# A change to a kernel

A Trainium2 kernel in raw Bass. Each change is traced through the code before it is run; then its result is given, and at the end why.

## The inputs

The reference program's inputs, by name, type and shape:

~~~text
x: float32 [6250, 128]
src: int32 [100000]
dst: int32 [100000]
edge_attr_128: float32 [100000, 128]
edge_attr_16: float32 [100000, 16]
edge_weight: float32 [100000]
L0_gnn_Wm1: float32 [306, 128]
L0_gnn_bm1: float32 [128]
L0_gnn_Wm2: float32 [128, 128]
L0_gnn_bm2: float32 [128]
L0_gnn_Wm3: float32 [128, 128]
L0_gnn_bm3: float32 [128]
L0_gnn_Wu1: float32 [256, 128]
L0_gnn_bu1: float32 [128]
L0_gnn_Wu2: float32 [128, 128]
L0_gnn_bu2: float32 [128]
L0_gnn_Wi1: float32 [128, 128]
L0_gnn_bi1: float32 [128]
L0_gnn_Wi2: float32 [128, 128]
L0_gnn_bi2: float32 [128]
L1_gnn_att_w: float32 [1, 384]
L1_gnn_att_b: float32 [1]
~~~

## The kernel

This version passes the check below. Parts that the changes do not touch are left out, as marked.

~~~python
import math
N, E, H = 6250, 100000, 128
P = 128
NB = 49
NP = NB * P
ME = 512
M = 196
LASTB = E - ME
DUP = M * ME - E
TR = 6400
K = 4
RAD = 50
GRP = 4
W = 78
TOP = NP - W
FULL = NB - 1
NE, NGP, NOD = 8, 6, 4
NRD, NVAL, NQW = 6, 3, 4
NWN, NO2, NPR = 4, 4, 2
NCT, NCO, NCP = 7, 6, 3
RC = H + 3
GROUPS = ((62, 6, 504, 408), (51, 5, 404, 324), (39, 4, 296, 232), (27, 3, 188, 148), (17, 2, 104, 80))
NG = len(GROUPS)
FIRST = [sum(q[0] for q in GROUPS[:i]) for i in range(NG)]
LAST = [sum(q[0] for q in GROUPS[:i + 1]) - 1 for i in range(NG)]
CAP = [q[1] * P for q in GROUPS]
FILL = 4
NCST = 264
STAGE = 9400
def edge0(m):
    return min(m * ME, LASTB)
def group_of(m):
    return next(i for i in range(NG) if m <= LAST[i])
def make_units():
    out = []
    for g, (_, k, _, _) in enumerate(GROUPS):
        nb = min(3, 6 // k)
        out += [(g, b, min(nb, NB - b), 0, k) for b in range(0, NB, nb)]
    return out
def make_nodes():
    done = [min(M, math.ceil(math.sqrt(2 * P * (j + 1) / N) * E / ME) + 2) for j in range(NPAIR - 2)] + [M, M]
    tick = []
    for k in done:
        tick.append(max(k + 8, tick[-1] + 5) if tick else k + 8)
    return done, tick
NPAIR = 25
NDONE, NTICK = make_nodes()
PAIRS = [list(range(2 * j, min(2 * j + 2, NB))) for j in range(NPAIR)]
EARLY = 14
BATCH = ((0, 2 * EARLY), (2 * EARLY, NB))
FIRSTB = NTICK[EARLY - 1] + 5
FIRSTB += FIRSTB + EARLY + 7 in NTICK
R0 = M - 6
LASTT = NTICK[-1] + 5
RL = LASTT - R0
RE = RL - 2
FREE, NFREE = 896, 20
C1 = LAST[0] + 1
NEARLY = C1
NQ, NM = P - W, N // (P - W)
NLK = 4
assert NQ * NM == N and NM < P
def limits():
    low = [2 * P * sum(1 for k in NDONE[:-2] if k <= m) for m in range(M)]
    high = [FREE - W if m < NFREE else 2 * EARLY * P - W if m < NEARLY else TOP for m in range(M)]
    return low, high
UNITS = make_units()
NU = len(UNITS)
N0 = sum(1 for q in UNITS if q[0] == 0)
SKIP = 3
def make_ticks():
    ticks = {}
    first = 0
    for g in range(NG):
        n = sum(1 for q in UNITS if q[0] == g) + (SKIP if g == 0 else 0)
        if g < NG - 1:
            a = max(LAST[g] + 7, RL + (BATCH[1][1] - BATCH[1][0] + 1) // 2 + 13)
            d = LAST[g + 1] + 7 - a
            for j in range(n):
                ticks.setdefault(a + j * d // n, []).append(first + j)
        else:
            ticks.setdefault(M + 5, []).extend(range(first, first + n + 2))
        first += n
    return ticks
def unit_at(k):
    u = k if k < N0 else k - SKIP if k >= N0 + SKIP else NU
    return u if u < NU else None
UTICK = make_ticks()
def make_fills():
    out = []
    for g, (_, k, mn, mnl) in enumerate(GROUPS):
        for r in range(mn, k * P, 28):
            out.append((g, 0, FULL, r, min(r + 28, k * P)))
        out.append((g, FULL, NB, mnl, k * P))
    return out
FILLS = make_fills()
USED = {"z0": 2, "zx": 1, "z1": 1, "brow": 48, "cst": 16, "risrc": 64, "ridst": 64, "ld": 224, "c0": 1, "c1": 5,
        "b3": 48, "r0": 12, "rt": 8, "r1": 8, "r2": 12, "xt": 13, "xtc": 13, "r3": 8, "bsr": 1, "relrow": 3, "rd": 64, "rb": 1,
        "rel": 2, "flag": 1, "c2": 5, "wt": 2, "c3": 1, "wready": 1, "pp": 13, "pv": 13, "qp": 13, "qv": 13, "tp": 208, "tq": 208,
        "acc0": 2, "lim": 16}
class Eng:
    def __init__(self, e, met=(), base=()):
        self.e, self.met, self.base = e, dict(met), dict(base)
    def wait_ge(self, sem, value):
        if value > 0:
            value += self.base.get(sem.name, 0)
        if self.met.get(sem.name, 0) < value:
            self.e.wait_ge(sem, value)
            self.met[sem.name] = value
class Region:
    def __init__(self, t, size):
        self.t, self.size, self.off = t, size, 0
    def take(self, shape, dt, words):
        assert self.off + words <= self.size
        v = self.t[:, self.off:self.off + words]
        self.off += words
        if dt is not None:
            v = v.bitcast(dt)
        if len(shape) == 2:
            v = v.rearrange("p (a b) -> p a b", a=shape[0])
        if len(shape) == 3:
            v = v.rearrange("p (a b c) -> p a b c", a=shape[0], b=shape[1])
        return v
PRO = ("z0", "zx", "z1", "brow", "cst", "risrc", "ridst", "ld", "c0", "c1", "b3", "r0", "rt", "r1", "r2", "xt", "xtc",
       "r3", "bsr", "relrow", "rd", "rb", "rel", "flag", "c2", "wt", "c3", "wready", "pp", "pv", "qp", "qv", "tp", "tq",
       "acc0", "lim") + tuple(f"pt{i}" for i in range(6))
LAYER = (tuple(f"rb{i}" for i in range(3)) + tuple(f"qw{i}" for i in range(NQW)) + tuple(f"gp{i}" for i in range(NGP))
         + tuple(f"wb{i}" for i in range(4))
         + ("rsq", "rad", "oh", "od", "otd", "cnt", "h1p", "h1", "h2p", "h2", "w", "acch", "zacch", "rks", "rk", "rkm", "rkr",
            "rkt", "idx", "idxe", "tot", "totd", "pat", "zf", "ok", "self"))
NODES = ("n0", "nz", "nu", "n1", "nt", "n2", "nr", "n3", "nx", "mvs", "dv", "ac", "chain", "rstd", "xn", "sq", "dots",
         "abt", "abc", "abw")
ROWS = (tuple(f"ea{i}" for i in range(NE)) + tuple(f"sc{i}" for i in range(NE)) + tuple(f"wn{i}" for i in range(NWN))
        + ("odr", "bwp", "dm", "lb", "rp", "acce", "zacc"))
REST = tuple(f"ct{i}" for i in range(NCT)) + ("abb", "coh", "apc", "cpr", "cas", "clg", "csg", "cmm", "cev", "fd", "f0", "f1", "f2", "r",
                                            "f5", "f6", "out")
GENERAL = ("gat", "sc0", "sc1", "sc2", "sc3", "ix", "tz", "wb", "rsq", "rad", "h1p", "h1", "h2p", "h2", "oh", "ohp", "oht", "selp",
           "sel", "rp", "rs", "idx", "ea", "dot", "cnt", "tl", "np", "ht", "z1p", "z1", "u", "ut", "uc", "z2", "r",
           "y", "xy", "hs", "dv", "ac", "chain", "abp", "mkp", "lg", "at", "oha", "smm", "f", "out", "x", "xt", "xtc", "z")
def gnn_kernel(nc, A, out):
    import concourse.bass as bass
    from concourse import mybir
    from contextlib import ExitStack
    f32, bf16, i32 = mybir.dt.float32, mybir.dt.bfloat16, mybir.dt.int32
    ALU, ACT, AX = mybir.AluOpType, mybir.ActivationFunctionType, mybir.AxisListType
    V, S, T, G, SP = nc.vector, nc.scalar, nc.tensor, nc.gpsimd, nc.sync
    COEFF = -0.5 / (10.0 / 49.0) ** 2
    ctx = ExitStack()
    with ctx:
        def sb(name, shape, dt=f32):
            return ctx.enter_context(nc.sbuf_tensor(name, shape, dt))
        def dr(name, shape, dt=f32):
            return nc.dram_tensor(name, shape, dt, kind="Internal").ap()
        def region(name, size):
            return Region(sb(name, [P, size]), size)
        def take(reg, shape, dt=f32):
            n = 1
            for k in shape:
                n *= k
            return reg.take(shape, None if dt == f32 else dt, n // 2 if dt == bf16 else n)
        s = {n: ctx.enter_context(nc.semaphore(n)) for n in PRO + LAYER + NODES + ROWS + REST}
        g = dict(zip(GENERAL, [s[n] for n in REST] + [s[n] for n in PRO if n in USED and n not in ("ld", "b3", "lim")]))
        banks = [ctx.enter_context(nc.psum_tensor(f"bank{i}", [P, 512], f32)) for i in range(8)]
        rx, rt, ra = region("rx", 6400), region("rt", NP), region("ra", NB * (H + 2) + NP)
# ... lines 165 to 206 left out
        ring = region("ring", 17408)
# ... lines 208 to 225 left out
        ones1 = take(ra, [1])
        assert ra.off <= NB * (H + 2) + FREE + NGP * 4 * H
        ra.off = NB * (H + 2) + FREE + NGP * 4 * H
        relrow, qrow = [take(ra, [2, ME], bf16) for _ in range(2)]
        stp = [take(ring, [4, H]) for _ in range(13)]
# ... lines 231 to 233 left out
        ring.off = STAGE
        stq = [take(ring, [4, H]) for _ in range(13)]
        ring.off = 0
        SETS = (("s", "src", 0), ("d", "dst", 1))
        SPANS = ((P, 0), (M - P, P))
        def doubled(t):
            return t[:, 0:DUP // P, M - 1], t[0:DUP % P, DUP // P:DUP // P + 1, M - 1]
        LOADED = ((wm3, A["L0_gnn_Wm3"]),
# ... lines 242 to 252 left out
        LASTROWS = ((0, 96), (96, N - FULL * P))
# ... lines 254 to 257 left out
            def index_rows(name, u):
                for e0, n, p0, j in ((0, P, 0, 0), (P * ME, 64, 0, 1), ((P + 64) * ME, 3, 64, 1), (LASTB, 1, 67, 1)):
                    SP.dma_start(rows[p0:p0 + n, u, j, :], A[name][e0:e0 + n * ME].rearrange(
                        "(m e) -> m e", e=ME)).then_inc(s["ri" + name], 16)
# ... lines 262 to 299 left out
        LD, RI = 14 * 16, 4 * 16
        PT = 16
        def tables_done(e):
            e.wait_ge(s["tp"], 13 * 16)
            e.wait_ge(s["tq"], 13 * 16)
# ... lines 305 to 502 left out
            def __init__(self, e, sem, n=0):
                self.e, self.sem, self.n = e, sem, n
            def then(self, i):
                i.then_inc(self.sem, 1)
                self.n += 1
                self.e.wait_ge(self.sem, self.n)
        def rstd_act(e, x, kd, o, c0=0, c1=NB):
            e.wait_ge(x["dv"], kd + 1)
            S.activation(o[:, c0:c1], o[:, c0:c1], ACT.Sqrt).then_inc(x["ac"], 1)
        def rstd_start(x, o, c0=0, c1=NB):
            V.tensor_scalar(o[:, c0:c1], mv[:, c0:c1, 1], 1e-5, None, ALU.add).then_inc(x["dv"], 1)
        def rstd_end(e, x, c, ka, o, c0=0, c1=NB):
            e.wait_ge(x["ac"], ka + 1)
            c.then(V.reciprocal(o[:, c0:c1], o[:, c0:c1]))
        def rstd_dve(e, x, c, ka, o):
            rstd_start(x, o)
            rstd_end(e, x, c, ka, o)
        def log_scale_root(e, x, kd, c0=0, c1=NB):
            e.wait_ge(x["dv"], kd + 1)
            S.activation(nb[2][:, c0:c1], nb[1][:, c0:c1], ACT.Sqrt).then_inc(x["ac"], 1)
        def log_scale_logs(e, x, kd, c0=0, c1=NB):
            e.wait_ge(x["dv"], kd + 2)
            S.activation(nb[5][:, c0:c1], nb[4][:, c0:c1], ACT.Ln, bias=1.0)
            S.activation(nb[6][:, c0:c1], nb[4][:, c0:c1], ACT.Ln, scale=-1.0, bias=1.0).then_inc(x["ac"], 1)
        def log_scale_act(e, x, kd):
            log_scale_root(e, x, kd)
            log_scale_logs(e, x, kd)
        def log_scale_first(x, c0=0, c1=NB):
            V.tensor_scalar(nb[1][:, c0:c1], nb[1][:, c0:c1], 1e-30, None, ALU.max).then_inc(x["dv"], 1)
        def log_scale_second(e, x, ka, c0=0, c1=NB):
            e.wait_ge(x["ac"], ka + 1)
            V.tensor_scalar(nb[4][:, c0:c1], nb[2][:, c0:c1], 0.9999998807907104, None, ALU.min).then_inc(x["dv"], 1)
# ... lines 535 to 556 left out
        def log_scale_dve(e, x, c, ka, split):
            log_scale_first(x)
            log_scale_second(e, x, ka)
            log_scale_last(e, x, c, ka, split)
        def image_scale_act(e, x, kd, ka, c0=0, c1=NB):
            e.wait_ge(x["dv"], kd + 1)
            S.activation(nb[2][:, c0:c1], nb[1][:, c0:c1], ACT.Sqrt).then_inc(x["ac"], 1)
            e.wait_ge(x["ac"], ka + 1)
            S.activation(nb[4][:, c0:c1], nb[2][:, c0:c1], ACT.Tanh).then_inc(x["ac"], 1)
        def image_scale_first(x, c0=0, c1=NB):
            V.tensor_scalar(nb[1][:, c0:c1], nb[1][:, c0:c1], 1e-30, None, ALU.max).then_inc(x["dv"], 1)
        def image_scale_last(e, x, c, ka, c0=0, c1=NB):
            n2, n4, n5 = (nb[k][:, c0:c1] for k in (2, 4, 5))
            e.wait_ge(x["ac"], ka + 2)
            c.then(V.reciprocal(n5, n2))
            c.then(V.tensor_tensor(n5, n5, n4, ALU.mult))
            c.then(V.tensor_scalar(n4, n4, 1e-15, None, ALU.max))
            c.then(V.reciprocal(n4, n4))
            c.then(V.tensor_scalar(n4, n4, 0.996, 1.0, ALU.mult, ALU.min))
            c.then(V.tensor_tensor(n5, n5, n4, ALU.mult))
        def image_scale_dve(e, x, c, ka):
            image_scale_first(x)
            image_scale_last(e, x, c, ka)
# ... lines 580 to 583 left out
        ra.off = NB * (H + 2) + FREE
        gp = [take(ra, [4, H]) for _ in range(NGP)]
        rad = [take(ra, [ME]) for _ in range(4)]
        ohd = [take(ring, [4, W]) for _ in range(NOD)]
# ... lines 588 to 609 left out
        bwin = [take(ring, [W]) for _ in range(NWN)]
        row = [take(ring, [4, RC]) for _ in range(NE)]
        assert ring.off >= STAGE + 13 * 4 * H
        pat = take(ring, [FILL * RC])
        lgs = [take(ring, [4]) for _ in range(2)]
        TICKS = range(-6, LASTT)
        ZBLOCKS = [(b, min(b + 7, NB)) for b in range(FREE // P, NB, 7)]
        ZACC = 16 * len(ZBLOCKS)
        def chunk(t, lag):
            return t - lag if 0 <= t - lag < M else None
        def small_bank(t):
            return banks[(3, 7)[t % 2]]
        def small_done(e, t):
            e.wait_ge(s["w"], min(M, t - 7))
            e.wait_ge(s["rk"], min(M, t - 1))
            e.wait_ge(s["rp"], min(M, t - 1 - R0))
        def small_free(e, t):
            e.wait_ge(s["acch"], min(M, t - 8))
            e.wait_ge(s["tot"], min(M, t - 2))
            e.wait_ge(s["cnt"], min(M, t - 2))
            e.wait_ge(s["acce"], min(M, t - R0 - 2))
        def pair_at(t, k):
            for j in range(NPAIR):
                if NTICK[j] + k == t:
                    return j, PAIRS[j], len(PAIRS[j])
            return None, None, None
        def window(eng, m):
            return eng.value_load(baser[0:1, m:m + 1], min_val=0, max_val=TOP)
        def radial_load(e, q, wb, sem):
            for half in range(2):
                for c in range(2):
                    e0 = edge0(q * GRP + half * 2 + c)
                    SP.dma_start(wb[64 * half:64 * half + 64, c, :], A["edge_weight"][e0:e0 + ME].rearrange(
                        "(o e) -> o e", o=1).to_broadcast([64, ME])).then_inc(sem, 16)
        def duo_at(t, ahead):
            q, r = divmod(t + ahead, 2)
            return (2 * q, 2 * q + 1) if r == 0 and 0 <= q < M // 2 else ()
        def dist_load(e, i):
            e0 = edge0(i)
            SP.dma_start(rad[i % NRD][64:128, :], A["edge_weight"][e0:e0 + ME].rearrange("(o e) -> o e", o=1).to_broadcast(
                [64, ME])).then_inc(s[f"wb{i % 4}"], 16)
        def radial_exp(rd, wb):
            return S.activation(rd, wb, ACT.Exp, scale=COEFF)
        NBATCH = [(c1 - c0 + 1) // 2 for c0, c1 in BATCH]
        TBATCH = (FIRSTB, LASTT)
        def batch_at(t):
            for u in range(2):
                c0, c1 = BATCH[u]
                k = t - TBATCH[u]
                if 0 <= k < NBATCH[u] + 9:
                    return u, c0, c1, k
            return None, None, None, None
        def blocks_of(u, k):
            c0, c1 = BATCH[u]
            return range(c0 + 2 * k, min(c0 + 2 * k + 2, c1)) if 0 <= k < NBATCH[u] else ()
        def batch_act(e, t):
            u, c0, c1, k = batch_at(t)
            if u is None:
                return
            n = NBATCH[u]
            if k == 0:
                rstd_act(e, s, 3 * u, nb[0], c0, c1)
            for b in blocks_of(u, k - 2):
                e.wait_ge(s["rstd"], u + 1)
                S.activation(x_sb[:, b, :], x_sb[:, b, :], ACT.Identity, scale=nb[0][:, b:b + 1],
                             bias=nb[2][:, b:b + 1]).then_inc(s["xn"], 1)
            for b in blocks_of(u, k - 3):
                e.wait_ge(s["xn"], b + 1)
                e.wait_ge(s["sq"], b - 1)
                S.activation(sqj[b % 2], x_sb[:, b, :], ACT.Square, accum_out=nb[1][:, b:b + 1]).then_inc(s["sq"], 1)
            if k == n + 4:
                log_scale_root(e, s, 3 * u + 1, c0, c1)
            if k == n + 5:
                log_scale_logs(e, s, 3 * u + 1, c0, c1)
        def batch_dve(e, c, t):
            u, c0, c1, k = batch_at(t)
            if u is None:
                return
            n = NBATCH[u]
            if k == 0:
                e.wait_ge(s["mvs"], 2 * c1)
                rstd_start(s, nb[0], c0, c1)
            if k == 1:
                rstd_end(e, s, c, 3 * u, nb[0], c0, c1)
                V.scalar_tensor_tensor(out=nb[2][:, c0:c1], in0=mv[:, c0:c1, 0], scalar=-1.0, in1=nb[0][:, c0:c1], op0=ALU.mult,
                                       op1=ALU.mult).then_inc(s["rstd"], 1)
            for b in blocks_of(u, k - 3):
                e.wait_ge(s["xn"], b + 1)
                e.wait_ge(s["abw"], 48 * u)
                for j in range(2):
                    e.wait_ge(s["dots"], 2 * b + j - 1)
                    V.tensor_tensor_reduce(out=dotj[j], in0=x_sb[:, b, :], in1=attw[:, j, :], scale=1.0, scalar=0.0,
                                           op0=ALU.mult, op1=ALU.add, accum_out=ab[j][:, b:b + 1]).then_inc(s["dots"], 1)
            if k == n + 4:
                e.wait_ge(s["sq"], c1)
                log_scale_first(s, c0, c1)
            if k == n + 5:
                log_scale_second(e, s, 3 * u + 1, c0, c1)
            if k == n + 6:
                e.wait_ge(s["dots"], 2 * c1)
                log_scale_last(e, s, c, 3 * u + 1, False, c0, c1)
            if k == n + 7:
                m = c1 - c0
                e.wait_ge(s["abt"], u + 1)
                e.wait_ge(s["abw"], 48 * u)
                c.then(V.tensor_copy(abr[0:m, :], banks[(4, 1)[u]][0:m, 0:P]))
                V.tensor_copy(abq[0:m, :], banks[(4, 1)[u]][0:m, P:2 * P]).then_inc(s["abc"], 1)
        def batch_pe(e, t):
            u, c0, c1, k = batch_at(t)
            if u is not None and k == NBATCH[u] + 7:
                e.wait_ge(s["chain"], (u + 1) * (1 + CHLOG) + u * CHTAB)
                for n, lag in (("nz", 1), ("nt", 2), ("nr", 3), ("nx", 4)):
                    e.wait_ge(s[n], sum(1 for j in range(NPAIR) if NTICK[j] + lag <= t))
                e.wait_ge(s["h1"], M if u else 0)
                for j in range(2):
                    i = T.transpose(banks[(4, 1)[u]][0:c1 - c0, j * P:(j + 1) * P], ab[j][:, c0:c1], ident)
                i.then_inc(s["abt"], 1)
        CHLOG, CHTAB = 17, 1
        def tables_read(e, t):
            e.wait_ge(s["abc"], 1 if t > FIRSTB + NBATCH[0] + 7 else 0)
        def batch_sp(e, t):
            u, c0, c1, k = batch_at(t)
            if u is not None and k == NBATCH[u] + 8:
                e.wait_ge(s["abc"], u + 1)
                if u == 0:
                    SP.dma_start(btab.rearrange("(b f) -> b f", f=P)[c0:c1, :], abq[0:c1 - c0, :]).then_inc(s["abw"], 16)
                SP.dma_start(bval.rearrange("(b f) -> b f", f=P)[c0:c1, :], abq[0:c1 - c0, :]).then_inc(s["abw"], 16)
                SP.dma_start(atab.rearrange("(b f) -> b f", f=P)[c0:c1, :], abr[0:c1 - c0, :]).then_inc(s["abw"], 16)
        lk = {"oht": s["otd"], "prd": s["h1p"], "dot": s["h1"]}
        def look(e, name, i):
            if i >= C1:
                e.wait_ge(lk[name], M + i - C1 + 1)
        def row_load(e, i):
            e0 = edge0(i)
            if i >= NE:
                e.wait_ge(s[f"sc{i % NE}"], 64 * (i // NE))
                e.wait_ge(s["rp"], i - NE + 1)
            SP.dma_start(row[i % NE][:, :, 0:H], A["edge_attr_128"][e0:e0 + ME, :].rearrange(
                "(s p) f -> p s f", p=P)).then_inc(s[f"ea{i % NE}"], 16)
        def window_load(e, i):
            e.wait_ge(s["abw"], 48)
            e.wait_ge(s["dm"], i - NWN + 1)
            SP.dma_start(bwin[i % NWN], btab[bass.ds(window(SP, i), W)].rearrange("(o w) -> o w", o=1).to_broadcast(
                [P, W])).then_inc(s[f"wn{i % NWN}"], 16)
        def rows_loaded(e, i):
            for j in range(NE):
                if i >= j:
                    e.wait_ge(s[f"ea{j}"], 16 * ((i - j) // NE + 1))
        def windows_loaded(e, i):
            for j in range(NWN):
                e.wait_ge(s[f"wn{j}"], 16 * ((i - j) // NWN + 1))
        def slots_done(e, i):
            for j in range(NE):
                if i >= j:
                    e.wait_ge(s[f"sc{j}"], 64 * ((i - j) // NE + 1))
        def rows_sp(e, r):
            if 0 <= r + 3 < M:
                row_load(e, r + 3)
            if 0 <= r + 3 < C1:
                window_load(e, r + 3)
        def rows_pool(e, i):
            e.wait_ge(s["idx"], i + 1)
            e.wait_ge(s["idxe"], 4)
            e.wait_ge(s["zf"], 16 * len(FILLS))
            e.wait_ge(s["lb"], i + 1)
            for n in range(4):
                G.indirect_dma_start(
                    out=gtab[group_of(i)][:, :], out_offset=bass.IndirectOffsetOnAxis(ap=idx[:, n, i:i + 1], axis=0),
                    in_=row[i % NE][:, n, :], in_offset=None).then_inc(s[f"sc{i % NE}"], 16)
        def rows_act(e, i):
            if 0 <= i < M:
                e.wait_ge(s[f"ea{i % NE}"], 16 * (i // NE + 1))
                S.copy(row[i % NE][:, :, RC - 1:RC], lo["s"][:, :, i:i + 1])
                e.wait_ge(s["dm"], i + 1)
                if i < C1:
                    for n in range(4):
                        k = S.activation(prod[i % NPR][:, n, :], prod[i % NPR][:, n, :], ACT.Identity,
                                         accum_out=row[i % NE][:, n, H:H + 1])
                    k.then_inc(s["lb"], 1)
                else:
                    for n in range(4):
                        k = S.activation(prl[i % NPR][:, n, :], prl[i % NPR][:, n, :], ACT.Identity, accum_out=lgs[i % 2][:, n:n + 1])
                    k.then_inc(lk["dot"], 1)
                    look(e, "dot", i)
                    S.activation(row[i % NE][:, :, H:H + 1], lgs[i % 2].rearrange("p (s o) -> p s o", o=1), ACT.Sigmoid,
                                 bias=attb[:, :]).then_inc(s["lb"], 1)
        def row_bank(i):
            return small_bank(R0 + i + 1) if i < RL - 1 else banks[(3, 7, 4)[i % 3]]
        def rows_read(e, r):
            i = r - 2 if r - 2 < RL - 1 else r - 3
            if 0 <= i < M and not (i == RL - 2 and r == RL + 1):
                if i < RL - 1:
                    small_done(e, R0 + r)
                e.wait_ge(s["rp"], i + 1)
                if i >= NFREE:
                    e.wait_ge(s["zacc"], ZACC)
                e.wait_ge(s["zacch"], 1)
                e.wait_ge(s["acce"], i)
                v = acce[:, bass.ds(window(V, i), W)]
                V.tensor_tensor(v, v, row_bank(i)[:, 256:256 + W], ALU.add).then_inc(s["acce"], 1)
        def rows_dve(e, r):
            i = r
            if 0 <= i < M:
                v = prod[i % NPR] if i < C1 else prl[i % NPR]
                e.wait_ge(s["lb"], i - NPR + 1)
                e.wait_ge(s["rp"], i - NO2 + 1)
                V.tensor_tensor(od2[i % NO2], iotap[:, 0:W].rearrange("p (o b) -> p o b", o=1).to_broadcast([P, 4, W]),
                                rel[:, :, i:i + 1].to_broadcast([P, 4, W]), ALU.is_equal).then_inc(s["odr"], 1)
                e.wait_ge(s[f"ea{i % NE}"], 16 * (i // NE + 1))
                V.tensor_tensor(v[:, :, 0:H], row[i % NE][:, :, 0:H], attp.rearrange("p (o f) -> p o f", o=1).to_broadcast(
                    [P, 4, H]), ALU.mult)
                if i >= C1:
                    bk = banks[(1, 2)[i % 2]][:, :].rearrange("p (s m) -> p s m", s=4)
                    look(e, "prd", i)
                    for n in range(4):
                        V.scalar_tensor_tensor(out=v[:, n, H:H + NM], in0=iota[:, 0:NM], scalar=srcm[:, n, i:i + 1], in1=bk[:, n, 0:NM],
                                               op0=ALU.is_equal, op1=ALU.mult)
                    V.tensor_copy(v[:, :, H + NM:H + NM + 1], bk[:, :, NM:NM + 1]).then_inc(s["dm"], 1)
                    return
                e.wait_ge(s[f"wn{i % NWN}"], 16 * (i // NWN + 1))
                e.wait_ge(s["dm"], i)
                V.tensor_copy(bwinp, bwin[i % NWN]).then_inc(s["bwp"], 1)
                e.wait_ge(s["odr"], i + 1)
                e.wait_ge(s["bwp"], i + 1)
                V.tensor_tensor(v[:, :, H:H + W], od2[i % NO2], bwinp.rearrange("p (o b) -> p o b", o=1).to_broadcast([P, 4, W]),
                                ALU.mult).then_inc(s["dm"], 1)
        def rows_pe(e, r, first):
            i = r - 1
            if 0 <= i < M:
                bk = row_bank(i)
                if i < RL - 1:
                    small_free(e, R0 + r)
                else:
                    e.wait_ge(s["acce"], max(i - 2, RL - 1))
                e.wait_ge(s["odr"], i + 1)
                e.wait_ge(s[f"ea{i % NE}"], 16 * (i // NE + 1))
                for n in range(4):
                    k = T.matmul(bk[:, 256:256 + W], row[i % NE][:, n, 0:H], od2[i % NO2][:, n, :], start=(first and n == 0),
                                 stop=(n == 3), skip_group_check=True)
                k.then_inc(s["rp"], 1)
        def layer_sp(e):
            settled(e)
            for k in range(NQW):
                SP.dma_start(qw[k][W:P, :], A["L0_gnn_Wm1"][256:256 + RAD, :]).then_inc(s[f"qw{k}"], 16)
            for t in TICKS:
                for i in duo_at(t, 1):
                    e.wait_ge(s["h1p"], i - NRD + 1)
                    e.wait_ge(s["rsq"], i - 3)
                    dist_load(e, i)
                i = chunk(t, 0)
                if i is not None:
                    e.wait_ge(s["otd"], i - 2)
                    SP.dma_start(rb[i % 3][0:W].rearrange("p s e -> p (s e)"), reld[i:i + 1, :].to_broadcast([W, ME])).then_inc(
                        s[f"rb{i % 3}"], 16)
                i = chunk(t, 0)
                if i is not None:
                    e.wait_ge(s["h1p"], i - NQW + 1)
                    SP.dma_start(qw[i % NQW][0:W], qtab[bass.ds(window(SP, i), W), :]).then_inc(s[f"qw{i % NQW}"], 16)
                if 8 <= t < 8 + 2 * len(FILLS) and t % 2 == 0:
                    q, b0, b1, r0, r1 = FILLS[(t - 8) // 2]
                    e.wait_ge(s["pat"], 1)
                    SP.dma_start(
                        gtab[q][0:NB * CAP[q], :].rearrange("(b r) f -> b (r f)", r=CAP[q])[b0:b1, r0 * RC:r1 * RC].rearrange(
                            "b (r f) -> b r f", f=FILL * RC),
                        pat[0:b1 - b0, :].rearrange("p (o f) -> p o f", o=1).to_broadcast(
                            [b1 - b0, (r1 - r0) // FILL, FILL * RC])).then_inc(s["zf"], 16)
                if t == M + 4:
                    e.wait_ge(s["h1p"], M)
                    for b0, b1 in ZBLOCKS:
                        SP.dma_start(acce[:, b0 * P:b1 * P].rearrange("p (b f) -> p b f", f=H), zerof[:, 0:H].rearrange(
                            "p (o f) -> p o f", o=1).to_broadcast([P, b1 - b0, H])).then_inc(s["zacc"], 16)
                batch_sp(e, t)
                rows_sp(e, t - R0)
        def layer_pool(e):
            e.wait_ge(s["tp"], 13 * 16)
            e.wait_ge(s["r2"], 3)
            e.wait_ge(s["b3"], 48)
            e.wait_ge(s["rb"], 1)
            e.wait_ge(s["c1"], 5)
            e.wait_ge(s["r3"], 5)
            for t in TICKS:
                i = chunk(t, 0)
                if i is not None:
                    e.wait_ge(s["h1p"], i + 1 - NGP)
                    for n in range(4):
                        G.indirect_dma_start(
                            out=gp[i % NGP][:, n, :], out_offset=None, in_=ptab[:, :],
                            in_offset=bass.IndirectOffsetOnAxis(ap=gis[:, n, i:i + 1], axis=0)).then_inc(s[f"gp{i % NGP}"], 16)
            for i in range(RE):
                rows_pool(e, i)
        def layer_act(e):
            settled(e)
            for t in TICKS:
                i = chunk(t, 5)
                if i is not None:
                    e.wait_ge(s["h2p"], i + 1)
                    e.wait_ge(s["w"], i - NVAL + 1)
                    S.activation(val[i % NVAL].rearrange("p s f -> p (s f)"), banks[(2, 6)[i % 2]][:, :], ACT.Silu).then_inc(
                        s["h2"], 1)
                for i in duo_at(t, 0):
                    v = rad[i % NRD][64:128, :]
                    e.wait_ge(s[f"wb{i % 4}"], 16 * (i // 4 + 1))
                    S.activation(v, v, ACT.Square, bias=noffu[64:128]).then_inc(s["rsq"], 1)
                for i in duo_at(t, -1):
                    v = rad[i % NRD][64:128, :]
                    e.wait_ge(s["rsq"], i + 1)
                    radial_exp(v, v).then_inc(s["rad"], 1)
                if 0 <= t < 7:
                    S.copy(acch[:, 7 * t * H:7 * (t + 1) * H].rearrange("p (b f) -> p b f", f=H), zerof.rearrange(
                        "p (o f) -> p o f", o=1).to_broadcast([P, 7, H]))
                if t == 6:
                    S.copy(acce[:, 0:FREE].rearrange("p (b f) -> p b f", f=H), zerof.rearrange(
                        "p (o f) -> p o f", o=1).to_broadcast([P, FREE // P, H])).then_inc(s["zacch"], 1)
                i = chunk(t, 3)
                if i is not None:
                    e.wait_ge(s["h1p"], i + 1)
                    e.wait_ge(s["h2p"], i - 1)
                    S.activation(h1[i % 2], banks[(1, 5)[i % 2]][:, :], ACT.Silu, bias=bcol[:, 3:4]).then_inc(s["h1"], 1)
                j, bl, n = pair_at(t, 3)
                if j is not None:
                    e.wait_ge(s["n2"], j + 1)
                    e.wait_ge(s["n3"], j)
                    S.activation(nr[:, 0:n, :], banks[4][:, 0:n * P].rearrange("p (u f) -> p u f", u=n), ACT.Silu,
                                 bias=b21[:, :]).then_inc(s["nr"], 1)
                j, bl, n = pair_at(t, 1)
                if j is not None:
                    e.wait_ge(s["nz"], j + 1)
                    e.wait_ge(s["n1"], j)
                    S.activation(nu[:, 0:n, :], nz[:, 0:n, :], ACT.Silu).then_inc(s["nu"], 1)
                batch_act(e, t)
                rows_act(e, t - R0)
        def ranks_ready(e):
            tmp = idx[:, 0, :].bitcast(f32)
            e.wait_ge(s["r2"], 12)
            V.memset(pos0[:, 0, :], 0.0).then_inc(s["rks"], 1)
            for n in range(1, 4):
                V.tensor_tensor(pos0[:, n, :], hi["s"][:, 0, :], hi["s"][:, n, :], ALU.is_equal).then_inc(s["rks"], 1)
            for j, (n, u) in enumerate(((2, 1), (3, 1), (3, 2))):
                e.wait_ge(s["rks"], 4 + 2 * j)
                V.tensor_tensor(tmp, hi["s"][:, u, :], hi["s"][:, n, :], ALU.is_equal).then_inc(s["rks"], 1)
                e.wait_ge(s["rks"], 5 + 2 * j)
                V.tensor_tensor(pos0[:, n, :], pos0[:, n, :], tmp, ALU.add).then_inc(s["rks"], 1)
            e.wait_ge(s["rks"], 10)
            for q in range(NG):
                v = pos0[:, :, FIRST[q]:LAST[q] + 1]
                V.scalar_tensor_tensor(out=v, in0=hi["s"][:, :, FIRST[q]:LAST[q] + 1], scalar=float(CAP[q]), in1=v, op0=ALU.mult,
                                       op1=ALU.add).then_inc(s["rks"], 1)
        def tiles_ready(e):
            e.wait_ge(s["tp"], 13 * 16)
            e.wait_ge(s["flag"], 1)
            e.wait_ge(s["pv"], 13)
            V.tensor_copy(iotap, iota).then_inc(s["acc0"], 1)
            V.tensor_copy(attp, attw[:, 2, :]).then_inc(s["acc0"], 1)
            V.memset(acc[:, 1, :], 0.0)
            V.memset(pat, 0.0).then_inc(s["self"], 1)
            for n in range(4):
                V.tensor_scalar(drow[:, n:n + 1], pcol, float(n * P + NB * CAP[NG - 1]), None, ALU.add)
                V.tensor_scalar(drow0[:, n:n + 1], pcol, float(n * P + NB * CAP[0]), None, ALU.add)
            V.memset(rtot, 0.0)
            for v in ohs:
                k = V.memset(v, 0.0)
            k.then_inc(s["idxe"], 1)
            e.wait_ge(s["idxe"], 1)
            V.scalar_tensor_tensor(out=dearly, in0=iota[:, 0:RE].rearrange("p (o i) -> p o i", o=1).to_broadcast([P, 4, RE]),
                                   scalar=float(ME), in1=drow0.rearrange("p (s o) -> p s o", o=1).to_broadcast([P, 4, RE]),
                                   op0=ALU.mult, op1=ALU.add).then_inc(s["idxe"], 1)
            e.wait_ge(s["rks"], 10 + NG)
            for v, d in zip(doubled(pos0), (drow[:, 0:DUP // P], drow[0:DUP % P, DUP // P:DUP // P + 1])):
                V.tensor_copy(v, d).then_inc(s["rks"], 1)
            e.wait_ge(s["self"], 1)
            for n in range(FILL):
                k = V.memset(pat[:, (n + 1) * RC - 1:(n + 1) * RC], -1.0)
            k.then_inc(s["pat"], 1)
            e.wait_ge(s["rks"], 12 + NG)
            e.wait_ge(s["acc0"], 2)
        def layer_dve(e):
            c = Chain(e, s["chain"])
            settled(e)
            for r in row:
                V.memset(r[:, :, H + 1:H + 2], 1.0)
            for t in TICKS:
                rows_read(e, t - R0)
                i = chunk(t, 8)
                if i is not None:
                    e.wait_ge(s["zacch"], 1)
                    e.wait_ge(s["acch"], i)
                    small_done(e, t)
                    v = acch[:, bass.ds(window(V, i), W)]
                    V.tensor_tensor(v, v, small_bank(t - 1)[:, 0:W], ALU.add).then_inc(s["acch"], 1)
                i = chunk(t, 2)
                if i is not None:
                    small_done(e, t)
                    e.wait_ge(s["tot"], i)
                    e.wait_ge(s["totd"], group_of(i))
                    V.tensor_tensor(rlocp, rtot, small_bank(t - 1)[:, 128:128 + NB], ALU.add).then_inc(s["rkt"], 1)
                    V.tensor_tensor(rtot, rtot, small_bank(t - 1)[:, 192:192 + NB], ALU.add).then_inc(s["tot"], 1)
                    e.wait_ge(s["cnt"], i)
                    e.wait_ge(s["nz"], sum(1 for q in NTICK if q + 1 < t))
                    V.tensor_tensor(acc[:, 1, :], acc[:, 1, :], small_bank(t - 1)[:, 344:344 + NB], ALU.add).then_inc(s["cnt"], 1)
                i = chunk(t, 0)
                if i is not None:
                    l, h, hs = ohl[i % 2], ohh[i % 2], ohs[i % 3]
                    e.wait_ge(s["rk"], i - 1)
                    V.tensor_tensor(l, iotap.rearrange("p (o b) -> p o b", o=1).to_broadcast([P, 4, P]),
                                    lo["d"][:, :, i:i + 1].to_broadcast([P, 4, P]), ALU.is_equal)
                    V.tensor_tensor(h[:, :, 0:NB], iotap[:, 0:NB].rearrange("p (o b) -> p o b", o=1).to_broadcast([P, 4, NB]),
                                    hi["d"][:, :, i:i + 1].to_broadcast([P, 4, NB]), ALU.is_equal)
                    e.wait_ge(s["rkm"], i - 2)
                    V.tensor_tensor(hs[:, :, 0:NB], iotap[:, 0:NB].rearrange("p (o b) -> p o b", o=1).to_broadcast([P, 4, NB]),
                                    hi["s"][:, :, i:i + 1].to_broadcast([P, 4, NB]), ALU.is_equal).then_inc(s["oh"], 1)
                    e.wait_ge(s["rk"], i - 2)
                    e.wait_ge(s["oh"], i + 1)
                    with nc.allow_low_precision("counts up to four"):
                        V.tensor_reduce(hsum[i % 3][:, 0:NB], hs[:, :, 0:NB].rearrange("p s b -> p b s"), AX.X, ALU.add).then_inc(
                            s["rks"], 1)
                i = chunk(t, 5)
# ... lines 1026 to 1030 left out
                if i is not None:
# ... lines 1032 to 1041 left out
                    if i == LAST[q]:
                        _, _, mn, mnl = GROUPS[q]
                        e.wait_ge(s["tot"], i + 1)
                        V.tensor_reduce(gmm[:, 0:1], rtot, AX.X, ALU.max)
# ... lines 1046 to 1100 left out
        def layer_pe(e):
            settled(e)
            for t in TICKS:
# ... lines 1104 to 1115 left out
                if i is not None:
# ... lines 1117 to 1119 left out
                    for n in range(4):
                        T.matmul(small_bank(t)[:, 344:344 + NB], l[:, n, :], h[:, n, 0:NB], start=(first and n == 0), stop=(n == 3),
                                 skip_group_check=True)
                    e.wait_ge(s["rks"], 12 + NG + i + 1)
                    T.matmul(small_bank(t)[:, 128:128 + NB], ltb[:, :], hsum[i % 3][:, 0:NB], start=False, stop=True,
                             skip_group_check=True)
                    T.matmul(small_bank(t)[:, 192:192 + NB], onesb[:, :], hsum[i % 3][:, 0:NB], start=False, stop=True,
                             skip_group_check=True).then_inc(s["rk"], 1)
                    first = False
                rows_pe(e, t - R0, first)
                i = chunk(t, 5)
                if i is not None:
# ... lines 1132 to 1136 left out
                    for n in range(4):
                        k = T.matmul(bk[:, n * P:(n + 1) * P], h1[i % 2][:, n * P:(n + 1) * P], wm2[:, :], start=False, stop=True,
                                     skip_group_check=True)
                    k.then_inc(s["h2p"], 1)
                i = chunk(t, 3)
                if i is not None:
                    v, bk = gp[i % NGP], banks[(1, 5)[i % 2]]
                    e.wait_ge(s["h1"], i - 1)
                    e.wait_ge(s[f"gp{i % NGP}"], 64 * (i // NGP + 1))
                    for n in range(4):
                        T.matmul(bk[:, n * P:(n + 1) * P], v[:, n, :], ident, start=(n == 0), stop=False, is_transpose=True,
# ... lines 1148 to 1150 left out
                    T.matmul(bk[:, :], qw[i % NQW], rad[i % NRD], start=False, stop=True, skip_group_check=True).then_inc(
                        s["h1p"], 1)
                j, bl, n = pair_at(t, 4)
                if j is not None:
# ... lines 1155 to 1190 left out
        ring.off = 0
# ... lines 1192 to 1210 left out
        RTICKS = range(RL, M + 6)
        PARTS = ((0, 24), (24, NB))
        OWN = (6, 8, 9, 11)
        def unit(u):
            g, b0, nb, k0, nk = UNITS[u]
            return g, b0, nb, k0, nk, nb * nk
        def loaded(u):
            return sum(32 if v < N0 else 16 for v in range(u % NCT, u + 1, NCT))
        TAB = RL + NBATCH[1] + 9
        def look_loaded(e, i):
            e.wait_ge(s[f"pt{i % NLK}"], PT + 48 * ((i - C1 - (i - C1) % NLK) // NLK + 1))
        def rest_sp(e):
            def unit_load(u):
                g, b0, nb, k0, nk, nt = unit(u)
                slots_done(e, LAST[g])
                e.wait_ge(s["abw"], 80)
                e.wait_ge(s["cmm"], u - NCT + 1)
                v = gtab[g][0:NB * CAP[g], :].rearrange("(b p k) f -> p b (k f)", b=NB, p=P)
                SP.dma_start(ct[u % NCT][:, 0:nt, :].rearrange("p (b k) f -> p b (k f)", b=nb),
                             v[:, b0:b0 + nb, k0 * RC:(k0 + nk) * RC]).then_inc(s[f"ct{u % NCT}"], 16)
                if u < N0:
                    SP.dma_start(arow[u % NCT], atab[b0 * P:(b0 + 1) * P].rearrange("(o f) -> o f", o=1).to_broadcast([P, P])).then_inc(
                        s[f"ct{u % NCT}"], 16)
            def look_load(i):
                j = i % NLK
                e.wait_ge(s["pat"], 3)
                e.wait_ge(s["abw"], 80)
                look(e, "prd", i - NLK)
                for to, frm in ((lkr[j][0:NQ, :], srcq[i:i + 1, :].to_broadcast([NQ, ME])),
                                (lkr[j][NQ:P, :], reld[i:i + 1, :].to_broadcast([W, ME])),
                                (tw[j][NQ:P, NM:NM + 1], bval[bass.ds(window(SP, i), W)].rearrange("(w o) -> w o", o=1))):
                    SP.dma_start(to, frm).then_inc(s[f"pt{j}"], 16)
# ... lines 1243 to 1268 left out
        def rest_pool(e):
            for i in range(RE, M):
                rows_pool(e, i)
# ... lines 1272 to 1388 left out
            def image(h):
                c0, c1 = PARTS[h]
                image_scale_last(e, s, c, 6 + 2 * h, c0, c1)
                for b in range(c0, c1):
                    k = V.scalar_tensor_tensor(out=x_sb[:, b, :], in0=sup[:, b, :], scalar=nb[5][:, b:b + 1], in1=x_sb[:, b, :],
                                               op0=ALU.mult, op1=ALU.add)
                k.then_inc(s["f2"], 1)
            def moments(h):
                c0, c1 = PARTS[h]
                e.wait_ge(s["f2"], 2 * h + 1)
                for b in range(c0, c1):
                    k = V.bn_stats(sup[:, b, 0:6], x_sb[:, b, :])
                k.then_inc(s["f2"], 1)
                e.wait_ge(s["f2"], 2 * h + 2)
                for b in range(c0, c1):
                    k = V.bn_aggr(mv[:, b, :], sup[:, b, 0:6])
                c.then(k)
                rstd_start(s, nb[0], c0, c1)
            def norm_scale(h):
                c0, c1 = PARTS[h]
                rstd_end(e, s, c, 10 + h, nb[0], c0, c1)
                V.scalar_tensor_tensor(out=nb[2][:, c0:c1], in0=mv[:, c0:c1, 0], scalar=-1.0, in1=nb[0][:, c0:c1], op0=ALU.mult,
                                       op1=ALU.mult).then_inc(s["r"], 1)
# ... lines 1412 to 1425 left out
        def rest_pe(e):
            for r in RTICKS:
# ... lines 1428 to 1444 left out
                for u in UTICK.get(r, []):
                    if 4 <= u < NU + 4:
# ... lines 1447 to 1452 left out
                        for j in range(nb_):
                            for n in range(nk):
                                k = T.matmul(bk[:, j * (H + 2):(j + 1) * (H + 2)], coh1[(u - 4) % NCO][:, j * nk + n, :],
                                             ct[(u - 4) % NCT][:, j * nk + n, 0:H + 2], start=(j == 0 and n == 0),
                                             stop=(n == nk - 1), skip_group_check=True)
                        k.then_inc(s["cmm"], 1)
# ... lines 1459 to 1474 left out
        ZEROS = [(i, j) for i in range(K) for j in range(5)]
        def table_zeros(k, i, j):
            v = tabs[k][i].rearrange("(p r) c -> p r c", p=P)[:, j * 10:(j + 1) * 10, :]
            return SP.dma_start(v, zerof.rearrange("p (o f) -> p o f", o=1).to_broadcast([P, 10, H]))
        SCAT = [("h", "d", m) for m in range(M)] + [(k, k, m) for m in range(M) for k in "sd"]
        HOTS = [(k, m) for _, k, m in SCAT] + [(k, m) for m in range(M) for k in "ds"]
        NS, NH = len(SCAT), len(HOTS)
        def early_done(e):
            slots_done(e, RE - 1)
            rows_loaded(e, RL + 2)
            windows_loaded(e, RL + 2)
            e.wait_ge(s["rp"], RL - 1)
            e.wait_ge(s["acce"], RL - 2)
            e.wait_ge(s["lb"], RL)
            e.wait_ge(s["odr"], RL)
            e.wait_ge(s["abw"], 48)
            e.wait_ge(s["zacc"], ZACC)
            e.wait_ge(s["mvs"], 2 * NB)
            e.wait_ge(s["zf"], 16 * len(FILLS))
        LOADS = [("h", b) for b in range(NB)] + [(k, b) for b in range(NB) for k in "sd"]
        def general_sp(e):
# ... lines 1496 to 1513 left out
            for n in range(4):
                e.wait_ge(g[f"sc{n}"], 16 * NS)
            for j, (k, b) in enumerate(LOADS):
                e.wait_ge(g["np"], j)
# ... lines 1518 to 1524 left out
        def general_pool(e):
# ... lines 1526 to 1529 left out
            for m in range(M):
                e.wait_ge(g["h1p"], m)
                for tb, k, to in ((ptab, "s", ggp), (qtab, "d", ggq)):
                    for n in range(4):
                        G.indirect_dma_start(
                            out=to[:, n, :], out_offset=None, in_=tb[:, :],
                            in_offset=bass.IndirectOffsetOnAxis(ap=ggis[k][:, n, m:m + 1], axis=0)).then_inc(g["gat"], 16)
                while j < NS and (j <= m or m == M - 1):
                    e.wait_ge(g["rs"], j + 1)
                    e.wait_ge(g["idx"], 2 * j + 2)
                    for n in range(4):
                        e.wait_ge(g[f"sc{n}"], 16 * j)
                        G.indirect_dma_start(
                            out=tabs[SCAT[j][0]][n][:, :],
                            out_offset=bass.IndirectOffsetOnAxis(ap=gidx[:, n:n + 1], axis=0),
                            in_=grs[:, n, :], in_offset=None, compute_op=ALU.add).then_inc(g[f"sc{n}"], 16)
                    j += 1
        def general_act(e):
            early_done(e)
            def hot(j):
                e.wait_ge(g["ohp"], j + 1)
                S.copy(goht, banks[3][:, :].bitcast(bf16).rearrange("p (a e) -> p a e", a=8)).then_inc(g["oht"], 1)
            def scatter(j):
                e.wait_ge(g["selp"], j + 1)
                S.activation(gsel[:, :, :].rearrange("p s e -> p (s e)"), banks[4][:, :], ACT.Relu, bias=-1.0).then_inc(
                    g["sel"], 1)
                e.wait_ge(g["rp"], j + 1)
                for n in range(4):
                    e.wait_ge(g[f"sc{n}"], 16 * j)
                S.copy(grs[:, :, :].rearrange("p s f -> p (s f)"), banks[5][:, :]).then_inc(g["rs"], 1)
            for b in range(NB):
                e.wait_ge(g["xt"], b + 1)
                S.copy(xT[:, b * P:(b + 1) * P], banks[1][:, 0:P]).then_inc(g["xtc"], 1)
            for m in range(M):
                q = m // GRP
                if m % GRP == 0:
                    e.wait_ge(g["wb"], 64 * (q + 1))
                    S.activation(gwb, gwb, ACT.Square, bias=noff).then_inc(g["rsq"], 1)
                    e.wait_ge(g["rsq"], q + 1)
                    e.wait_ge(g["h1p"], m)
                    radial_exp(grad, gwb).then_inc(g["rad"], 1)
                e.wait_ge(g["h1p"], m + 1)
                S.activation(gh1[:, :], banks[1][:, :], ACT.Silu, bias=bcol[:, 3:4]).then_inc(g["h1"], 1)
                e.wait_ge(g["h2p"], m + 1)
                S.activation(gval[:, :, :].rearrange("p s f -> p (s f)"), banks[2][:, :], ACT.Silu).then_inc(g["h2"], 1)
                hot(m)
# ... lines 1576 to 1595 left out
        def general_dve(e):
# ... lines 1597 to 1610 left out
            def hot(j, done, count):
                k, m = HOTS[j]
                e.wait_ge(g["ohp"], j)
                if count:
                    e.wait_ge(done, count)
                for n in range(4):
                    V.tensor_scalar(gohl[:, n, :], iotab[:, :], lo[k][:, n, m:m + 1], None, ALU.is_equal)
                    i = V.tensor_scalar(gohh[:, n, :], iotab[:, :], hi[k][:, n, m:m + 1], None, ALU.is_equal)
                i.then_inc(g["oh"], 1)
            def scatter(j):
                _, k, m = SCAT[j]
                e.wait_ge(g["rp"], j + 1)
                V.scalar_tensor_tensor(out=gidf[:, :], in0=banks[6][:, 0:4], scalar=thr, in1=gmds[k][:, :, m], op0=ALU.is_lt,
                                       op1=ALU.mult).then_inc(g["idx"], 1)
                e.wait_ge(g["idx"], 2 * j + 1)
                for n in range(4):
                    e.wait_ge(g[f"sc{n}"], 16 * j)
                V.tensor_scalar(gidx[:, :], gidf[:, :], dummy, None, ALU.add).then_inc(g["idx"], 1)
            for j in range(M):
# ... lines 1630 to 1656 left out
            def norm(b):
                return V.tensor_scalar(x_sb[:, b, :], x_sb[:, b, :], mv[:, b, 0:1], nb[0][:, b:b + 1], ALU.subtract, ALU.mult)
# ... lines 1659 to 1707 left out
        def general_pe(e):
# ... lines 1709 to 1714 left out
            def hot(j):
                e.wait_ge(g["oh"], j + 1)
                e.wait_ge(g["oht"], j)
                bk = banks[3][:, :].bitcast(bf16).rearrange("p (a e) -> p a e", a=8)
                for n in range(4):
                    T.transpose(bk[:, n, :], gohl[:, n, :], identb[:, :])
                    i = T.transpose(bk[:, 4 + n, :], gohh[:, n, :], identb[:, :])
                i.then_inc(g["ohp"], 1)
            def scatter(j, have, count):
                e.wait_ge(g["oht"], j + 1)
                e.wait_ge(g["sel"], j)
                for n in range(4):
                    for u in range(2):
                        i = T.matmul(banks[4][:, n * P:(n + 1) * P], goht[:, 4 * u + n, :], goht[:, 4 * u + n, :],
                                     start=(n == 0 and u == 0), stop=(u == 1), skip_group_check=True)
                i.then_inc(g["selp"], 1)
                e.wait_ge(g["sel"], j + 1)
# ... lines 1732 to 1740 left out
            for m in range(M):
# ... lines 1742 to 1745 left out
                for n in range(4):
                    T.matmul(banks[1][:, n * P:(n + 1) * P], ggp[:, n, :], ident, start=False, stop=False, skip_group_check=True)
                    i = T.matmul(banks[1][:, n * P:(n + 1) * P], ggq[:, n, :], ident, start=False, stop=True,
                                 skip_group_check=True)
                i.then_inc(g["h1p"], 1)
                e.wait_ge(g["h2"], m)
                T.matmul(banks[2][:, :], onesb[:, :], bm2r[:, :, :].rearrange("p s f -> p (s f)"), start=True, stop=False,
                         skip_group_check=True)
                e.wait_ge(g["h1"], m + 1)
                for n in range(4):
                    i = T.matmul(banks[2][:, n * P:(n + 1) * P], gh1[:, n * P:(n + 1) * P], wm2[:, :], start=False, stop=True,
                                 skip_group_check=True)
                i.then_inc(g["h2p"], 1)
                hot(m)
                scatter(m, g["h2"], m + 1)
# ... lines 1761 to 1789 left out
            for m in range(M):
                for u in range(2):
# ... lines 1792 to 1794 left out
                    for n in range(4):
                        for k in range(3):
                            i = T.matmul(banks[4][:, n * NB:(n + 1) * NB], goht[:, n, :], abp[:, 1 - u, k, :],
                                         start=(n == 0 and k == 0), stop=(k == 2), skip_group_check=True)
                    i.then_inc(g["mkp"], 1)
                e.wait_ge(g["oha"], m + 1)
# ... lines 1801 to 1810 left out
        def body(e, prologue, layer, rest, general):
            e1 = Eng(e)
            prologue(e1)
            layer(e1)
            e1.wait_ge(s["ok"], 1)
            ok = e.value_load(okr[0:1, 0:1], min_val=0, max_val=1)
            with e.If(ok == 1):
                rest(Eng(e, e1.met))
            with e.Else():
                general(Eng(e, {n: v for n, v in e1.met.items() if n not in USED}, USED))
        block = ctx.enter_context(nc.Block())
        @block.sync
        def _(e):
            body(e, prologue_sp, layer_sp, rest_sp, general_sp)
        @block.gpsimd
        def _(e):
            body(e, lambda e: None, layer_pool, rest_pool, general_pool)
        @block.scalar
        def _(e):
            body(e, prologue_act, layer_act, rest_act, general_act)
        @block.vector
        def _(e):
            body(e, prologue_dve, layer_dve, rest_dve, general_dve)
        @block.tensor
        def _(e):
            body(e, prologue_pe, layer_pe, rest_pe, general_pe)
_INS = ['x', 'src', 'dst', 'edge_attr_128', 'edge_weight', 'L0_gnn_Wm1', 'L0_gnn_bm1', 'L0_gnn_Wm2', 'L0_gnn_bm2',
# ... lines 1838 to 1858 left out
def kernel(**inputs):
# ... lines 1860 to 1865 left out
    for name in _INS + ["consts"]:
        a = consts() if name == "consts" else _np.ascontiguousarray(inputs[name])
        arrays[f"in_{name}"] = a
        args[name] = nc.dram_tensor(f"in_{name}", a.shape, _mybir.dt.from_np(a.dtype), kind="ExternalInput").ap()
    out = nc.dram_tensor("out_0", (6250, 128), _mybir.dt.float32, kind="ExternalOutput").ap()
# ... lines 1871 to 1874 left out
~~~

## The check

Each version is built for the chip and then run in the instruction-level simulator with its race detector on. The run must end, and the outputs must be finite and agree with the reference within bounds. A version can fail by a data race, a semaphore race, a deadlock, NaN or inf, wrong values, a read of memory that it has not written, or a refusal by the build. The simulator fills memory that was never written with NaN and refuses most reads of bytes that still belong to an earlier tile.

## Change 1, to the kernel above

~~~diff
--- before.py
+++ after.py
@@ -26,6 +26,7 @@
 CAP = [q[1] * P for q in GROUPS]
 FILL = 4
 NCST = 264
+INFLIGHT = 2
 STAGE = 9400
 def edge0(m):
     return min(m * ME, LASTB)
@@ -767,12 +768,17 @@
                 row_load(e, r + 3)
             if 0 <= r + 3 < C1:
                 window_load(e, r + 3)
+        def landed(e, name, ring, k):
+            if k >= 0:
+                i = k // 4
+                e.wait_ge(s[f"{name}{i % ring}"], 64 * (i // ring) + 16 * (k % 4 + 1))
         def rows_pool(e, i):
             e.wait_ge(s["idx"], i + 1)
             e.wait_ge(s["idxe"], 4)
             e.wait_ge(s["zf"], 16 * len(FILLS))
             e.wait_ge(s["lb"], i + 1)
             for n in range(4):
+                landed(e, "sc", NE, 4 * i + n - INFLIGHT)
                 G.indirect_dma_start(
                     out=gtab[group_of(i)][:, :], out_offset=bass.IndirectOffsetOnAxis(ap=idx[:, n, i:i + 1], axis=0),
                     in_=row[i % NE][:, n, :], in_offset=None).then_inc(s[f"sc{i % NE}"], 16)
@@ -892,6 +898,7 @@
                 if i is not None:
                     e.wait_ge(s["h1p"], i + 1 - NGP)
                     for n in range(4):
+                        landed(e, "gp", NGP, 4 * i + n - INFLIGHT)
                         G.indirect_dma_start(
                             out=gp[i % NGP][:, n, :], out_offset=None, in_=ptab[:, :],
                             in_offset=bass.IndirectOffsetOnAxis(ap=gis[:, n, i:i + 1], axis=0)).then_inc(s[f"gp{i % NGP}"], 16)
~~~

### Trace

1. The hunks, in order.
 - `INFLIGHT = 2` is a Python constant; it takes no memory.
 - `landed(e, name, ring, k)` computes `i = k // 4` and waits on `s[f"{name}{i % ring}"]` for `64 * (i // ring) + 16 * (k % 4 + 1)`.
 - `rows_pool` gains `landed(e, "sc", NE, 4 * i + n - INFLIGHT)` before each of four scatters from `row[i % NE]` to `gtab`; semaphores `sc0` to `sc7`.
 - `layer_pool` gains the same call with `"gp", NGP` before each of four gathers from `ptab` into `gp[i % NGP]`; semaphores `gp0` to `gp5`.

2. Names and scope. `ROWS` declares `sc0` to `sc7` from NE = 8, and `LAYER` declares `gp0` to `gp5` from NGP = 6. The parameter `ring` hides the region of that name only inside `landed`, which never uses the region. `landed` is defined at kernel level before `layer_pool` and `rest_pool` run. No operand, shape or buffer changes, so no space sum is needed.

3. Values for the gathers, i = 0.
 - n = 0 and n = 1: k = -2 and -1, no wait.
 - n = 2: k = 0, wait `gp0 >= 16`.
 - n = 3: k = 1, wait `gp0 >= 32`.
 For i = 1, n = 0 gives k = 2, `gp0 >= 48`; n = 1 gives k = 3, `gp0 >= 64`; n = 2 gives k = 4, `gp1 >= 16`. For i = 6 (second lap), n = 2 gives k = 24, `gp0 >= 80`, which is 64 from lap 0 plus 16. At i = 195, n = 3 gives k = 781, hence i = 195, lap 32, slot 3, `gp3 >= 2048 + 32`. The thresholds agree with four increments of 16 per chunk.

4. Can the waits hang? Each asks only for gathers or scatters already issued by the same queue, two DMAs earlier. At i = 0, n = 2, two gathers on `gp0` have been issued and will bring it to 32, above 16. No wait needs the DMA that follows it. In `rows_pool` the same holds, and `rest_pool` goes on from RE with the carried `e1.met`: at i = RE, n = 0 it waits on chunk RE-1, whose scatters were issued in `layer_pool`. No cycle arises from these waits.

5. Does `Eng.wait_ge` drop or distort any? `met` records the largest value waited for, and each semaphore's thresholds rise: 16, 32, 48, 64, 80. All are emitted. `base` is empty on the layer and rest paths.

6. Which increments can meet `gp0 >= 16`? At i = 0, n = 2 the outstanding DMAs are gathers 0 and 1, both with `.then_inc(s[f"gp{i % NGP}"], 16)` on `gp0`. Nothing stands between their issues, since k = -1 waits for nothing. The question is whether gather 0 must finish first. The Trainium skill's DMA page says that nothing orders DMAs across the 16 engines, that a SWDGE completion is made of +1 writes from separate engines, and that when two DMAs in flight share one semaphore, a threshold meant for one can be filled by the other's early completions. So 16 can be reached by a mixture of gather 0's and gather 1's increments, with gather 0 still moving. The wait does not identify the DMA it names.

7. Does a later wait repair this? At n = 3, `gp0 >= 32` is asked with gathers 0, 1 and 2 issued; gather 2's increments may be among the 32. At i = 1, n = 0, `gp0 >= 48` is asked with all four issued. Only `gp0 >= 64` is a full total. The ambiguous wait itself has already been passed.

8. Were the earlier waits of this kind? The printed consumer in `layer_pe` waits `64 * (i // NGP + 1)`, the whole of a chunk's four gathers. `row_load` waits `64 * (i // NE)` and `slots_done` waits `64 * ((i - j) // NE + 1)`, likewise totals. Lap 1 on `gp0` follows the h1p wait, which follows the total of lap 0, so those waits cannot be met across laps. The partial thresholds 16, 32 and 48 are new.

9. The scatters, i = 0: n = 2 waits `sc0 >= 16` with scatters 0 and 1 both in flight on `sc0`; the same ambiguity. At i = 8, n = 2, `sc0 >= 80` is asked after scatters 0 and 1 of chunk 8, again two candidates.

10. Does data suffer? `landed` guards only further issue. The readers of `gp` still wait for totals, `row` slots are reused after 64 per lap, and `gtab` readers use `slots_done`. Values and memory order therefore remain closed by the old waits. `settled` and parts of `layer_pe` are left out and do not bear on this.

11. Weighing. No space, legality, deadlock or data fault was found. The partial waits are met by increments of different unordered DMAs, on every schedule by construction, first at `gp0 >= 16` in chunk 0. The forecast is a semaphore race; the remaining doubt is whether the detector treats one Pool queue's completions as ordered.

Verdict before the run: it fails with a semaphore race (chance of passing: 17 in 100).

### Result

The version failed with a semaphore race.

~~~text
SemaphoreRace: Pool (I-9567) waits for semaphore $149 gp0 >= 16, which can be met by Pool (I-9561) (incremented it to 16) and also by Pool (I-9564) (incremented it to 32): on hardware the wait may pass after either.
~~~

## Trying a fix

Step 6 found this: I-9561 and I-9564 fit gathers 0 and 1 of chunk 0, counting `gp0` to 16 and 32. Step 9 names the same slip for `sc0`. Each wait must count everything issued on its semaphore; waiting once per pair supplies that and keeps `INFLIGHT = 2`.

~~~diff
--- before.py
+++ after.py
@@ -779,5 +779,6 @@
             e.wait_ge(s["lb"], i + 1)
             for n in range(4):
-                landed(e, "sc", NE, 4 * i + n - INFLIGHT)
+                if n % INFLIGHT == 0:
+                    landed(e, "sc", NE, 4 * i + n - 1)
                 G.indirect_dma_start(
                     out=gtab[group_of(i)][:, :], out_offset=bass.IndirectOffsetOnAxis(ap=idx[:, n, i:i + 1], axis=0),
@@ -899,5 +900,6 @@
                     e.wait_ge(s["h1p"], i + 1 - NGP)
                     for n in range(4):
-                        landed(e, "gp", NGP, 4 * i + n - INFLIGHT)
+                        if n % INFLIGHT == 0:
+                            landed(e, "gp", NGP, 4 * i + n - 1)
                         G.indirect_dma_start(
                             out=gp[i % NGP][:, n, :], out_offset=None, in_=ptab[:, :],
~~~

At n = 0 the wait asks for 64 per lap on the previous chunk's semaphore, at n = 2 for 32 more on the current one. Each is the sum of all increments issued there so far, and every later one is issued behind the wait. Within each loop at most two DMAs stay in flight. Only DMAs already issued are awaited, so no cycle appears. The remaining risk is a fault in left-out lines that the first message hid. Chance of passing: 93 in 100.

The patched version passed the check.

The run confirms that pair waits clear the race (not run on a chip). The patch cures it for `gp` and `sc`, though no run tested the `sc` hunk alone. It gives up the sliding window: the third DMA waits for both earlier ones. The two Pool loops are not counted together. "Each wait must count everything issued" is too strict: an uncounted increment ordered after the counted ones is safe too.

## Why change 1 failed

Where a wait counts DMA increments, an uncounted increment is safe only when ordered after the wait or after the increments it counted. By the Trainium skill's DMA page nothing orders two DMAs across engines, so the second gather's is neither. Before the change consumers waited for `64 * (i // NGP + 1)` or other whole totals. By the printed lines only the pacing of issue is spoiled on a chip; no data harm is shown (chip: not run).

The trace in hindsight. The forecast was right, by the true cause. Step 6 decided it, and it holds.

Step 11 left open whether the detector orders completions of one Pool queue; the message settles that it does not. The scatter waits of step 9 have the same form but were not reported by this run; the patched version mends them together with the gather waits. Step 10 set aside left-out lines, and no run tested its claim about data apart from the race.

To carry over. When a wait is added to throttle DMAs, check whether its threshold is the full total of everything then issued on that semaphore. If it is not, every uncounted increment must be ordered after the wait or after the counted ones. A partial count with two unordered DMAs in flight does not say which one landed.
